# A change to a kernel

A Trainium2 kernel in Tile for eight cores. Each change is traced through the code before it is run; then its result is given, and at the end why.

## The inputs

From the reference program:

~~~python
kernel_name = 'mk_prb_d1_jaxref_r4_14a4fa'
~~~

The reference program's inputs, by name, type and shape, before any split over the cores:

~~~text
L0_attn_x: bfloat16 [1, 4096, 256]
L0_attn_in_proj_w: bfloat16 [1024, 256]
L0_attn_conv_w: bfloat16 [512, 1, 4]
L0_attn_conv_b: bfloat16 [512]
L0_attn_x_proj_w: bfloat16 [544, 512]
L0_attn_dt_proj_w: bfloat16 [512, 512]
L0_attn_dt_proj_b: bfloat16 [512]
L0_attn_A_log: bfloat16 [512, 16]
L0_attn_D: bfloat16 [512]
L0_attn_out_proj_w: bfloat16 [256, 512]
L0_ffn_gate_w: bfloat16 [256, 8]
L0_ffn_w1: bfloat16 [8, 256, 1024]
L0_ffn_w2: bfloat16 [8, 1024, 256]
~~~

## The kernel

This version passes the check below. Lines that stand in the diff are not repeated here, as marked.

~~~python
import concourse.bass as bass
import concourse.tile as tile
from concourse import mybir
from concourse.expressions import smax
BF = mybir.dt.bfloat16
F32 = mybir.dt.float32
ALU = mybir.AluOpType
ACT = mybir.ActivationFunctionType
GROUPS = [list(range(8))]
NCH = 4
# ... lines 11 to 16 stand in the diff
    nc = tc.nc
    x = ins["L0_attn_x"]
    w_in = ins["L0_attn_in_proj_w"]
    w_conv = ins["L0_attn_conv_w"]
    b_conv = ins["L0_attn_conv_b"]
    w_xp = ins["L0_attn_x_proj_w"]
    w_dt = ins["L0_attn_dt_proj_w"]
    b_dt = ins["L0_attn_dt_proj_b"]
    a_log = ins["L0_attn_A_log"]
    d_vec = ins["L0_attn_D"]
    w_out = ins["L0_attn_out_proj_w"]
    w_gate = ins["L0_ffn_gate_w"]
    w1 = ins["L0_ffn_w1"]
    w2 = ins["L0_ffn_w2"]
    out = outs[0]
    pid = nc.partition_id()
    bc_dram = [nc.dram_tensor(f"bc_dram{j}", [32, CT], BF) for j in range(NCH)]
    with (
        tc.sbuf_pool(name="const", bufs=1) as cp,
# ... lines 36 to 168 stand in the diff
        xact = cp.tile([128, 4, NCH, 128], BF, name="xact")
        zs = cp.tile([128, 4, NCH, 128], BF, name="zs")
# ... lines 171 to 205 stand in the diff
            with tc.collective(replica_groups=GROUPS, shared_outs=[rx[:], bc_dram[j][:, :]], sems=2) as cc:
                n = cc.remote_dma_broadcast_einops(bc_dram[j][:, :], bcs[j][:], remote_sem=cc.sems[0],
                                                   repeat="R s t -> S s (R t)")
                cc.wait_inc(cc.sems[0], n, acquire=[bc_dram[j][:, :]])
                n = 0
                for c in range(2):
                    n += cc.remote_dma_broadcast_einops(
# ... lines 213 to 335 stand in the diff
        def stage_c(j):
            gt = wp.tile([128, 4, 128], BF, name="gt", bufs=2)
            nc.vector.tensor_tensor(out=gt[:], in0=y_rx[j][:], in1=zs[:, :, j, :], op=ALU.mult)
            nc.vector.tensor_tensor(out=gt[:], in0=gt[:], in1=dxz[:, :, j, :], op=ALU.add)
# ... lines 340 to 396 stand in the diff
~~~

## The check

Each version is built for the chip and then run in the instruction-level simulator with its race detector on. The run must end, and the outputs must be finite and agree with the reference within bounds. A version can fail by a data race, a semaphore race, a deadlock, NaN or inf, wrong values, a read of memory that it has not written, or a refusal by the build. The simulator fills memory that was never written with NaN and refuses most reads of bytes that still belong to an earlier tile. Tile gives a tile its slot at its first write; tiles of one tag take their slots in the order in which the code first writes them, while other ready work may be reordered; a deadlock over slots is found when the kernel is built.

## Change 1, to the kernel above

~~~diff
--- before.py
+++ after.py
@@ -11,6 +11,7 @@
 CT = 1024
 NPAIR = 8
 NE = 8
+NWARM = 10
 def input_shard_spec():
     return {}
 def kernel(tc, ins, outs):
@@ -36,133 +37,40 @@
         tc.sbuf_pool(name="work", bufs=2) as wp,
         tc.psum_pool(name="psum", bufs=2) as pp,
     ):
-        def pa(shape, dt=F32):
-            return pp.tile(shape, dt, tag="pa", bufs=3, name="pa")
         xt = cp.tile([128, NCH, 256], BF, name="xt")
         xh = cp.tile([12, 256], BF, name="xh")
-        nc.sync.dma_start(out=xt[:, 0, :], in_=x[0, bass.ds(pid * 128, 128), :])
-        nc.sync.dma_start(out=xh[0:3, :], in_=x[0, bass.ds(smax(pid * 128 - 3, 0), 3), :])
-        for j in range(1, NCH):
-            nc.sync.dma_start(out=xh[3 * j:3 * j + 3, :], in_=x[0, bass.ds(pid * 128 + (CT * j - 3), 3), :])
         win_n = wp.tile([128, 8, 256], BF, name="win_n", bufs=1)
-        wiv = w_in[:, :].rearrange("(a p) k -> p a k", p=128)
-        nc.sync.dma_start(out=win_n[:, 0:4, :], in_=wiv[:, 0:4, :])
         cw = cp.tile([128, 4, 4], BF, name="cw")
         cb = cp.tile([128, 4], BF, name="cb")
         dtb = cp.tile([128, 4], BF, name="dtb")
         dv = cp.tile([128, 4], BF, name="dv")
-        nc.sync.dma_start(out=cw[:], in_=w_conv[:, 0, :].rearrange("(a p) k -> p a k", p=128))
         wnat = wp.tile([128, 2, 4, 512], BF, name="wnat", tag="hT", bufs=2)
         wxp_n = wnat[:, 0]
         wdt_n = wnat[:, 1]
         wxb_n = wp.tile([32, 512], BF, name="wxb_n", bufs=1)
-        nc.sync.dma_start(out=wdt_n, in_=w_dt[:, :].rearrange("(a p) k -> p a k", p=128))
-        nc.sync.dma_start(out=wxp_n, in_=w_xp[0:512, :].rearrange("(a p) k -> p a k", p=128))
-        nc.sync.dma_start(out=wxb_n[:], in_=w_xp[512:544, :])
-        nc.sync.dma_start(out=cb[:], in_=b_conv[:].rearrange("(a p) -> p a", p=128))
-        nc.sync.dma_start(out=dtb[:], in_=b_dt[:].rearrange("(a p) -> p a", p=128))
         al = cp.tile([128, 8], BF, name="al")
-        for c in range(2):
-            for a in range(4):
-                nc.sync.dma_start(
-                    out=al[64 * c + 16 * a:64 * c + 16 * a + 16, :],
-                    in_=a_log[bass.ds(pid * 16 + 128 * a, 16), 8 * c:8 * c + 8],
-                )
-        for j in range(1, NCH):
-            nc.sync.dma_start(out=xt[:, j, :], in_=x[0, bass.ds(pid * 128 + CT * j, 128), :])
-        nc.sync.dma_start(out=win_n[:, 4:8, :], in_=wiv[:, 4:8, :])
-        nc.sync.dma_start(out=dv[:], in_=d_vec[:].rearrange("(a p) -> p a", p=128))
         gw = cp.tile([128, 2, NE], BF, name="gw")
-        nc.sync.dma_start(out=gw[:], in_=w_gate[:, :].rearrange("(k p) e -> p k e", p=128))
         wout_n = wp.tile([128, 2, 512], BF, name="wout_n", bufs=1)
-        nc.sync.dma_start(out=wout_n[:], in_=w_out[:, :].rearrange("(a p) k -> p a k", p=128))
         ident = cp.tile([128, 128], BF, name="ident")
-        ones = cp.tile([128, 128], BF, name="ones")
-        nc.vector.memset(ones[:], 1.0)
-        nc.gpsimd.affine_select(out=ident[:], in_=ones[:], pattern=[[-1, 128]], compare_op=ALU.is_equal,
-                                fill=0.0, base=0, channel_multiplier=1)
+        ones = cp.tile([128, 256], BF, name="ones")
         sel = cp.tile([128, 2, 128], BF, name="sel")
-        nc.gpsimd.memset(sel[:], 0.0)
-        for h in range(2):
-            for c in range(2):
-                nc.gpsimd.tensor_copy(sel[64 * c:64 * c + 64, h, 64 * h:64 * h + 64],
-                                      ident[64 * c:64 * c + 64, 64 * c:64 * c + 64])
         hm = cp.tile([12, 8], F32, name="hm")
-        nc.gpsimd.memset(hm[:], 1.0)
-        nc.gpsimd.memset(hm[0:3, 0:1], 0.0)
         mhalf = cp.tile([128, 1], F32, name="mhalf")
-        nc.vector.memset(mhalf[:], -0.5)
         mv = cp.tile([128, NCH, 2], F32, name="mv")
         rstd = cp.tile([128, NCH], F32, name="rstd")
         xn = cp.tile([128, NCH, 256], BF, name="xn")
         xhn = cp.tile([12, 256], BF, name="xhn")
-        def layernorm(src, m_v, r_s, dst, P, mask=None):
-            st = wp.tile([128, 6], F32, name="st", bufs=3)
-            nc.vector.bn_stats(out=st[0:P, :], in_=src)
-            nc.vector.bn_aggr(out=m_v, in_=st[0:P, :])
-            nc.vector.tensor_scalar_add(st[0:P, 0:1], m_v[:, 1:2], 1e-5)
-            nc.gpsimd.tensor_tensor(out=r_s, in0=st[0:P, 0:1], in1=mhalf[0:P, :], op=ALU.pow)
-            if mask is not None:
-                nc.vector.tensor_tensor(out=r_s, in0=r_s, in1=mask, op=ALU.mult)
-            nc.vector.tensor_scalar(out=dst, in0=src, scalar1=m_v[:, 0:1], scalar2=r_s, op0=ALU.subtract, op1=ALU.mult)
         hmv = cp.tile([12, 2], F32, name="hmv")
         hrs = cp.tile([12, 1], F32, name="hrs")
-        layernorm(xt[:, 0, :], mv[:, 0, :], rstd[:, 0:1], xn[:, 0, :], 128)
-        layernorm(xh[:], hmv[:], hrs[:], xhn[:], 12, mask=hm[:, bass.ds(pid, 1)])
         xnT = cp.tile([128, 2, NCH, 131], BF, name="xnT")
-        def transpose_to(dst, src_list, rows=128, eng=None):
-            n = len(src_list)
-            ps = pp.tile([128, n, 128], BF, tag="pa", bufs=3, name="pt")
-            for i, s in enumerate(src_list):
-                nc.tensor.transpose(ps[:, i, 0:rows], s, ident[0:rows, 0:rows])
-            if eng == "act":
-                nc.scalar.copy(out=dst, in_=ps[:, :, 0:rows])
-            else:
-                nc.vector.tensor_copy(dst, ps[:, :, 0:rows])
         winT = cp.tile([128, 2, 1024], BF, name="winT")
-        for k in range(2):
-            transpose_to(winT[:, k, 0:512].rearrange("p (a q) -> p a q", a=4),
-                         [win_n[:, a, 128 * k:128 * k + 128] for a in range(4)], eng="act" if k else None)
-        transpose_to(xnT[:, :, 0, 3:131], [xn[:, 0, 128 * k:128 * k + 128] for k in range(2)])
-        hps = pp.tile([128, 2, 12], BF, tag="pa", bufs=3, name="hps")
-        for k in range(2):
-            nc.tensor.transpose(hps[:, k, :], xhn[:, 128 * k:128 * k + 128], ident[0:12, 0:12])
-        for k in range(2):
-            nc.vector.tensor_copy(xnT[:, k, :, 0:3], hps[:, k, :].rearrange("p (j t) -> p j t", j=NCH))
-        cwf = cp.tile([128, 4, 4], F32, name="cwf")
-        nc.vector.tensor_copy(cwf[:], cw[:])
-        cbf = cp.tile([128, 4], F32, name="cbf")
-        nc.vector.tensor_copy(cbf[:], cb[:])
-        dtbf = cp.tile([128, 4], F32, name="dtbf")
-        nc.vector.tensor_copy(dtbf[:], dtb[:])
-        dvf = cp.tile([128, 4], F32, name="dvf")
-        nc.vector.tensor_copy(dvf[:], dv[:])
         dcw = cp.tile([128, 4, 4, 128], BF, name="dcw")
         dcb = cp.tile([128, 4, 128], BF, name="dcb")
         ddt = cp.tile([128, 4, 128], BF, name="ddt")
-        for a in range(4):
-            for k in range(4):
-                nc.vector.tensor_scalar_mul(dcw[:, a, k, :], ident[:], cwf[:, a, k:k + 1])
-            nc.vector.tensor_scalar_mul(dcb[:, a, :], ident[:], cbf[:, a:a + 1])
-            nc.vector.tensor_scalar_mul(ddt[:, a, :], ident[:], dtbf[:, a:a + 1])
+        dvf = cp.tile([128, 4], F32, name="dvf")
         wdtT = cp.tile([128, 4, 512], BF, name="wdtT")
         wxbT = cp.tile([128, 4, 128], BF, name="wxbT")
         wcT = cp.tile([128, 4, 512], BF, name="wcT")
-        def prep_dt():
-            nc.gpsimd.memset(wxbT[:], 0.0)
-            for k in range(4):
-                transpose_to(wdtT[:, k, :].rearrange("p (a q) -> p a q", a=4),
-                             [wdt_n[:, a, 128 * k:128 * k + 128] for a in range(4)], eng="act" if k % 2 else None)
-            transpose_to(wxbT[:, :, 0:32], [wxb_n[:, 128 * k:128 * k + 128] for k in range(4)], rows=32)
-            for m in range(4):
-                ps = pa([128, 512])
-                for e in range(4):
-                    nc.tensor.matmul(ps[:], lhsT=wxp_n[:, e, 128 * m:128 * m + 128], rhs=wdtT[:, e, :],
-                                     start=(e == 0), stop=(e == 3))
-                if m % 2:
-                    nc.scalar.copy(out=wcT[:, m, :], in_=ps[:])
-                else:
-                    nc.vector.tensor_copy(wcT[:, m, :], ps[:])
         afl = cp.tile([128, 8], F32, name="afl")
         nega = cp.tile([128, 8], F32, name="nega")
         xin = cp.tile([128, 4, NCH, 131], BF, name="xin")
@@ -171,35 +79,160 @@
         tx = [cp.tile([128, 4, 2, 128], BF, name=f"tx{j}") for j in range(NCH)]
         bcs = [cp.tile([32, 128], BF, name=f"bcs{j}") for j in range(NCH)]
         rxs = [None] * NCH
-        def stage_a1(j):
+        xT = cp.tile([128, 2, NCH, 128], BF, name="xT")
+        comb = cp.tile([128, NCH, NE], F32, name="comb")
+        acc = cp.tile([128, NCH, 256], F32, name="acc")
+        woutT = cp.tile([128, 4, 256], BF, name="woutT")
+        dxz = cp.tile([128, 4, NCH, 128], BF, name="dxz")
+        wts = {}
+        hts = {}
+        ats = {}
+        bcb = {}
+        vs = {}
+        gs_ = {}
+        hprev = [None] * NPAIR
+        yps = [None] * NCH
+        y_rx = [None] * NCH
+        def copy(eng, out, in_):
+            if eng == "act":
+                nc.scalar.copy(out=out, in_=in_)
+            else:
+                nc.vector.tensor_copy(out, in_)
+        def h1(shape, dt=F32):
+            return pp.tile(shape, dt, tag="h1", bufs=2, name="h1")
+        def o2(shape, dt=F32):
+            return pp.tile(shape, dt, tag="o2", bufs=2, name="o2")
+        def pa(shape, dt=F32):
+            return pp.tile(shape, dt, tag="pa", bufs=1, name="pa")
+        def loads():
+            wiv = w_in[:, :].rearrange("(a p) k -> p a k", p=128)
+            nc.scalar.dma_start(out=win_n[:, 0:4, :], in_=wiv[:, 0:4, :])
+            nc.sync.dma_start(out=xt[:, 0, :], in_=x[0, bass.ds(pid * 128, 128), :])
+            nc.sync.dma_start(out=xh[0:3, :], in_=x[0, bass.ds(smax(pid * 128 - 3, 0), 3), :])
+            nc.scalar.dma_start(out=wdt_n, in_=w_dt[:, :].rearrange("(a p) k -> p a k", p=128))
+            for j in range(1, NCH):
+                nc.sync.dma_start(out=xh[3 * j:3 * j + 3, :], in_=x[0, bass.ds(pid * 128 + (CT * j - 3), 3), :])
+            nc.scalar.dma_start(out=wxp_n, in_=w_xp[0:512, :].rearrange("(a p) k -> p a k", p=128))
+            nc.sync.dma_start(out=cw[:], in_=w_conv[:, 0, :].rearrange("(a p) k -> p a k", p=128))
+            nc.sync.dma_start(out=cb[:], in_=b_conv[:].rearrange("(a p) -> p a", p=128))
+            nc.sync.dma_start(out=wxb_n[:], in_=w_xp[512:544, :])
+            nc.sync.dma_start(out=dtb[:], in_=b_dt[:].rearrange("(a p) -> p a", p=128))
+            av = a_log[:, :].rearrange("(a t) s -> a t s", a=4)
+            for c in range(2):
+                for a in range(4):
+                    nc.sync.dma_start(out=al[64 * c + 16 * a:64 * c + 16 * a + 16, :],
+                                      in_=a_log[bass.ds(pid * 16 + 128 * a, 16), 8 * c:8 * c + 8])
+            nc.sync.dma_start(out=xt[:, 1:4, :],
+                              in_=x[0, :, :].rearrange("(j t) d -> t j d", j=4)[bass.ds(pid * 128, 128), 1:4, :])
+            nc.sync.dma_start(out=win_n[:, 4:8, :], in_=wiv[:, 4:8, :])
+            nc.sync.dma_start(out=gw[:], in_=w_gate[:, :].rearrange("(k p) e -> p k e", p=128))
+            nc.sync.dma_start(out=dv[:], in_=d_vec[:].rearrange("(a p) -> p a", p=128))
+            nc.sync.dma_start(out=wout_n[:], in_=w_out[:, :].rearrange("(a p) k -> p a k", p=128))
+        def load_w1(e):
+            a1 = wp.tile([128, 2, 1024], BF, name="w1s", bufs=2)
+            nc.sync.dma_start(out=a1[:], in_=w1[e, :, :].rearrange("(k p) f -> p k f", p=128))
+            wts[1, e] = a1
+        def load_w2(e):
+            a2 = wp.tile([128, 8, 256], BF, name="w2s", bufs=2)
+            nc.sync.dma_start(out=a2[:], in_=w2[e, :, :].rearrange("(f p) d -> p f d", p=128))
+            wts[2, e] = a2
+        def constants():
+            nc.vector.memset(ones[:], 1.0)
+            nc.vector.memset(mhalf[:], -0.5)
+            nc.gpsimd.affine_select(out=ident[:], in_=ones[:, 0:128], pattern=[[-1, 128]], compare_op=ALU.is_equal,
+                                    fill=0.0, base=0, channel_multiplier=1)
+            nc.gpsimd.memset(hm[:], 1.0)
+            nc.gpsimd.memset(hm[0:3, 0:1], 0.0)
+            wps = pa([128, 256])
+            for _ in range(NWARM):
+                nc.tensor.matmul(wps[:], lhsT=ones[:, 0:128], rhs=ones[:], start=True, stop=True)
+        def constants2():
+            nc.gpsimd.memset(wxbT[:], 0.0)
+            nc.gpsimd.memset(sel[:], 0.0)
             for h in range(2):
-                ps = pa([128, 2, 131])
+                for c in range(2):
+                    nc.gpsimd.tensor_copy(sel[64 * c:64 * c + 64, h, 64 * h:64 * h + 64],
+                                          ident[64 * c:64 * c + 64, 64 * c:64 * c + 64])
+        def ln_a(src, m_v, r_s, P):
+            st = wp.tile([128, 6], F32, name="st", bufs=5)
+            nc.vector.bn_stats(out=st[0:P, :], in_=src)
+            nc.vector.bn_aggr(out=m_v, in_=st[0:P, :])
+            nc.vector.tensor_scalar_add(st[0:P, 0:1], m_v[:, 1:2], 1e-5)
+            nc.gpsimd.tensor_tensor(out=r_s, in0=st[0:P, 0:1], in1=mhalf[0:P, :], op=ALU.pow)
+        def ln_b(src, m_v, r_s, dst, mask=None):
+            if mask is not None:
+                nc.vector.tensor_tensor(out=r_s, in0=r_s, in1=mask, op=ALU.mult)
+            nc.vector.tensor_scalar(out=dst, in0=src, scalar1=m_v[:, 0:1], scalar2=r_s, op0=ALU.subtract, op1=ALU.mult)
+        def lna(j):
+            ln_a(xt[:, j, :], mv[:, j, :], rstd[:, j:j + 1], 128)
+        def lnb(j):
+            ln_b(xt[:, j, :], mv[:, j, :], rstd[:, j:j + 1], xn[:, j, :])
+        def transpose_to(dst, src_list, pool, rows=128, eng="dve"):
+            n = len(src_list)
+            ps = pool([128, n, 128], BF)
+            for i, s in enumerate(src_list):
+                nc.tensor.transpose(ps[:, i, 0:rows], s, ident[0:rows, 0:rows])
+            copy(eng, dst, ps[:, :, 0:rows])
+        def win_T(k, half, pool, eng):
+            transpose_to(winT[:, k, 512 * half:512 * half + 512].rearrange("p (a q) -> p a q", a=4),
+                         [win_n[:, 4 * half + a, 128 * k:128 * k + 128] for a in range(4)], pool, eng=eng)
+        def xn_T(j, pool, eng):
+            transpose_to(xnT[:, :, j, 3:131], [xn[:, j, 128 * k:128 * k + 128] for k in range(2)], pool, eng=eng)
+        def halo_T(pool):
+            hps = pool([128, 2, 12], BF)
+            for k in range(2):
+                nc.tensor.transpose(hps[:, k, :], xhn[:, 128 * k:128 * k + 128], ident[0:12, 0:12])
+            nc.vector.tensor_copy(xnT[:, :, :, 0:3], hps[:].rearrange("p k (j t) -> p k j t", j=NCH))
+        def diags():
+            idb = ident[:].unsqueeze(1).to_broadcast([128, 16, 128])
+            nc.vector.tensor_tensor(out=dcw[:].rearrange("p a k q -> p (a k) q"), in0=idb,
+                                    in1=cw[:].rearrange("p a k -> p (a k)").unsqueeze(2).to_broadcast([128, 16, 128]),
+                                    op=ALU.mult)
+        def diags2():
+            idb = ident[:].unsqueeze(1).to_broadcast([128, 4, 128])
+            for d, s in ((dcb, cb), (ddt, dtb)):
+                nc.vector.tensor_tensor(out=d[:], in0=idb, in1=s[:].unsqueeze(2).to_broadcast([128, 4, 128]),
+                                        op=ALU.mult)
+        def wdt_T(k, pool, eng):
+            transpose_to(wdtT[:, k, :].rearrange("p (a q) -> p a q", a=4),
+                         [wdt_n[:, a, 128 * k:128 * k + 128] for a in range(4)], pool, eng=eng)
+        def combine(m, pool, eng):
+            ps = pool([128, 512])
+            for e in range(4):
+                nc.tensor.matmul(ps[:], lhsT=wxp_n[:, e, 128 * m:128 * m + 128], rhs=wdtT[:, e, :],
+                                 start=(e == 0), stop=(e == 3))
+            copy(eng, wcT[:, m, :], ps[:])
+        def in_proj(j, pool, engs):
+            for h in range(2):
+                ps = pool([128, 2, 131])
                 for aa in range(2):
                     a = 2 * h + aa
                     for k in range(2):
                         nc.tensor.matmul(ps[:, aa, :], lhsT=winT[:, k, 128 * a:128 * a + 128], rhs=xnT[:, k, j, :],
                                          start=(k == 0), stop=(k == 1))
-                nc.vector.tensor_copy(xin[:, 2 * h:2 * h + 2, j, :], ps[:])
-            ps = pa([128, 4, 128])
+                copy(engs[h], xin[:, 2 * h:2 * h + 2, j, :], ps[:])
+        def conv(j, pool):
+            ps = pool([128, 4, 128])
             for a in range(4):
+                nc.tensor.matmul(ps[:, a, :], lhsT=dcb[:, a, :], rhs=ones[:, 0:128], start=True, stop=False)
                 for k in range(4):
                     nc.tensor.matmul(ps[:, a, :], lhsT=dcw[:, a, k, :], rhs=xin[:, a, j, k:k + 128],
-                                     start=(k == 0), stop=False)
-                nc.tensor.matmul(ps[:, a, :], lhsT=dcb[:, a, :], rhs=ones[:], start=False, stop=True)
+                                     start=False, stop=(k == 3))
             nc.scalar.activation(out=xact[:, :, j, :], in_=ps[:], func=ACT.Silu)
-        def stage_a2(j):
-            ps = pa([128, 4, 128])
+        def bcproj(j, pool, eng):
+            ps2 = pool([128, 128])
+            for m in range(4):
+                nc.tensor.matmul(ps2[:], lhsT=wxbT[:, m, :], rhs=xact[:, m, j, :], start=(m == 0), stop=(m == 3))
+            copy(eng, bcs[j][:], ps2[0:32, :])
+        def delta(j, pool):
+            ps = pool([128, 4, 128])
             for a in range(4):
+                nc.tensor.matmul(ps[:, a, :], lhsT=ddt[:, a, :], rhs=ones[:, 0:128], start=True, stop=False)
                 for m in range(4):
                     nc.tensor.matmul(ps[:, a, :], lhsT=wcT[:, m, 128 * a:128 * a + 128], rhs=xact[:, m, j, :],
-                                     start=(m == 0), stop=False)
-                nc.tensor.matmul(ps[:, a, :], lhsT=ddt[:, a, :], rhs=ones[:], start=False, stop=True)
+                                     start=False, stop=(m == 3))
             nc.scalar.activation(out=tx[j][:, :, 0, :], in_=ps[:], func=ACT.Softplus)
             nc.vector.tensor_tensor(out=tx[j][:, :, 1, :], in0=tx[j][:, :, 0, :], in1=xact[:, :, j, :], op=ALU.mult)
-            ps2 = pa([128, 128])
-            for m in range(4):
-                nc.tensor.matmul(ps2[:], lhsT=wxbT[:, m, :], rhs=xact[:, m, j, :], start=(m == 0), stop=(m == 3))
-            nc.vector.tensor_copy(bcs[j][:], ps2[0:32, :])
         def exchange(j):
             rx = wp.tile([128, 8, 2, 128], BF, name="rx", bufs=2)
             rxs[j] = rx
@@ -213,123 +246,117 @@
                         rx[64 * c:64 * c + 64], tx[j][:], remote_sem=cc.sems[1],
                         rearrange="R (S i) a b t -> S (a i) R b t", sizes=dict(i=16))
                 cc.wait_inc(cc.sems[1], n, acquire=[rx[:]])
-        def stage_z(j):
-            ps = pa([128, 4, 128])
+        def zproj(j, pool):
+            ps = pool([128, 4, 128])
             for a in range(4):
                 for k in range(2):
                     nc.tensor.matmul(ps[:, a, :], lhsT=winT[:, k, 512 + 128 * a:512 + 128 * a + 128],
                                      rhs=xnT[:, k, j, 3:131], start=(k == 0), stop=(k == 1))
             nc.scalar.activation(out=zs[:, :, j, :], in_=ps[:], func=ACT.Silu)
-        hprev = [None] * NPAIR
-        ats = {}
-        def exps(j):
-            for p in range(NPAIR):
-                at = wp.tile([128, CT], F32, name="at", bufs=8)
-                nc.scalar.activation(out=at[:].rearrange("p (r t) -> p r t", r=8), in_=rxs[j][:, :, 0, :],
-                                     func=ACT.Exp, scale=nega[:, p:p + 1])
-                ats[j, p] = at
-        y_rx = [None] * NCH
-        def scan(j):
-            yps = pp.tile([128, 512], F32, tag="y", bufs=1, name="yps")
-            for p in range(NPAIR):
-                bb = wp.tile([128, CT], BF, name="bb", bufs=4)
-                cb_ = wp.tile([128, CT], BF, name="cbt", bufs=4)
-                for c in range(2):
-                    r = 8 * c + p
-                    nc.sync.dma_start(out=bb[64 * c:64 * c + 64, :], in_=bc_dram[j][r, :].partition_broadcast(64))
-                    nc.sync.dma_start(out=cb_[64 * c:64 * c + 64, :],
-                                      in_=bc_dram[j][16 + r, :].partition_broadcast(64))
-                v = wp.tile([128, CT], BF, name="v", bufs=3)
-                ve = nc.gpsimd if p % 8 != 0 else nc.vector
-                ve.tensor_tensor(out=v[:].rearrange("p (r t) -> p r t", r=8), in0=rxs[j][:, :, 1, :],
-                                 in1=bb[:].rearrange("p (r t) -> p r t", r=8), op=ALU.mult)
-                h = wp.tile([128, CT], BF, name="h", bufs=10)
-                init = 0.0 if j == 0 else hprev[p][:, CT - 1:CT]
-                nc.vector.tensor_tensor_scan(out=h[:], data0=ats[j, p][:], data1=v[:], initial=init,
-                                             op0=ALU.mult, op1=ALU.add)
-                hprev[p] = h
-                g = wp.tile([128, CT], BF, name="g", bufs=3)
-                ge = nc.gpsimd if p % 4 == 2 else nc.vector
-                ge.tensor_tensor(out=g[:], in0=h[:], in1=cb_[:], op=ALU.mult)
-                for hh in range(2):
-                    nc.tensor.matmul(yps[:], lhsT=sel[:, hh, :], rhs=g[:, 512 * hh:512 * hh + 512],
-                                     start=(p == 0 and hh == 0), stop=(p == NPAIR - 1 and hh == 1))
+        def exp_(j, p):
+            at = wp.tile([128, CT], F32, name="at", bufs=8)
+            nc.scalar.activation(out=at[:].rearrange("p (r t) -> p r t", r=8), in_=rxs[j][:, :, 0, :],
+                                 func=ACT.Exp, scale=nega[:, p:p + 1])
+            ats[j, p] = at
+        def bcast(i):
+            j, p = divmod(i, NPAIR)
+            t = wp.tile([128, 2, CT], BF, name="bcb", bufs=4)
+            for c in range(2):
+                for m in range(2):
+                    r = 16 * m + 8 * c + p
+                    nc.sync.dma_start(out=t[64 * c:64 * c + 64, m, :], in_=bc_dram[j][r, :].partition_broadcast(64))
+            bcb[i] = t
+        def vmul(i, eng):
+            j, p = divmod(i, NPAIR)
+            v = wp.tile([128, CT], BF, name="v", bufs=3)
+            eng.tensor_tensor(out=v[:].rearrange("p (r t) -> p r t", r=8), in0=rxs[j][:, :, 1, :],
+                              in1=bcb[i][:, 0, :].rearrange("p (r t) -> p r t", r=8), op=ALU.mult)
+            vs[i] = v
+        def scan(i):
+            j, p = divmod(i, NPAIR)
+            h = wp.tile([128, CT], BF, name="h", bufs=10)
+            init = 0.0 if j == 0 else hprev[p][:, CT - 1:CT]
+            nc.vector.tensor_tensor_scan(out=h[:], data0=ats[j, p][:], data1=vs[i][:], initial=init,
+                                         op0=ALU.mult, op1=ALU.add)
+            hprev[p] = h
+        def gmul(i, eng):
+            p = i % NPAIR
+            g = wp.tile([128, CT], BF, name="g", bufs=3)
+            eng.tensor_tensor(out=g[:], in0=hprev[p][:], in1=bcb[i][:, 1, :], op=ALU.mult)
+            gs_[i] = g
+        def ymm(i, first, last):
+            j = i // NPAIR
+            if first:
+                yps[j] = pp.tile([128, 512], F32, tag="y", bufs=1, name="yps")
+            for hh in range(2):
+                nc.tensor.matmul(yps[j][:], lhsT=sel[:, hh, :], rhs=gs_[i][:, 512 * hh:512 * hh + 512],
+                                 start=(first and hh == 0), stop=(last and hh == 1))
+        ytxs = {}
+        def yevac(j, engs):
             ytx = wp.tile([64, CT], BF, name="ytx", bufs=2)
             for hh in range(2):
-                nc.vector.tensor_copy(ytx[:, 512 * hh:512 * hh + 512], yps[64 * hh:64 * hh + 64, :])
+                copy(engs[hh], ytx[:, 512 * hh:512 * hh + 512], yps[j][64 * hh:64 * hh + 64, :])
+            ytxs[j] = ytx
+        def ysend(j):
             yr = cp.tile([128, 4, 128], BF, name=f"yr{j}")
             y_rx[j] = yr
             with tc.collective(replica_groups=GROUPS, shared_outs=[yr[:]], sems=1) as cc:
-                n = cc.remote_dma_broadcast_einops(yr[:], ytx[:], remote_sem=cc.sems[0],
+                n = cc.remote_dma_broadcast_einops(yr[:], ytxs[j][:], remote_sem=cc.sems[0],
                                                    rearrange="R (a i) (S t) -> S (R i) a t", sizes=dict(i=16))
                 cc.wait_inc(cc.sems[0], n, acquire=[yr[:]])
-        xT = cp.tile([128, 2, NCH, 128], BF, name="xT")
-        comb = cp.tile([128, NCH, NE], F32, name="comb")
-        acc = cp.tile([128, NCH, 256], F32, name="acc")
-        def gating():
+        lo = wp.tile([128, NCH, NE], F32, name="lo", bufs=1)
+        mk = wp.tile([128, NCH, NE], F32, name="mk", bufs=1)
+        def gating_a(pool, eng):
             for j in range(NCH):
-                transpose_to(xT[:, :, j, :], [xt[:, j, 128 * k:128 * k + 128] for k in range(2)])
-            gs = pa([128, NE])
+                transpose_to(xT[:, :, j, :], [xt[:, j, 128 * k:128 * k + 128] for k in range(2)], pool, eng=eng)
+        def gating_b(pool):
+            lg = pool([128, NCH + 1, NE])
             for k in range(2):
-                nc.tensor.matmul(gs[:], lhsT=ones[:], rhs=gw[:, k, :], start=(k == 0), stop=(k == 1))
-            gss = wp.tile([128, NE], F32, name="gss", bufs=1)
-            nc.vector.tensor_copy(gss[:], gs[:])
-            lg = pa([128, NCH, NE])
+                nc.tensor.matmul(lg[:, NCH, :], lhsT=ones[:, 0:128], rhs=gw[:, k, :], start=(k == 0), stop=(k == 1))
             for j in range(NCH):
                 for k in range(2):
                     nc.tensor.matmul(lg[:, j, :], lhsT=xT[:, k, j, :], rhs=gw[:, k, :], start=(k == 0), stop=(k == 1))
-            nm = wp.tile([128, NCH], F32, name="nm", bufs=1)
-            nc.vector.tensor_scalar_mul(nm[:], mv[:, :, 0], -1.0)
-            lo = wp.tile([128, NCH, NE], F32, name="lo", bufs=1)
             m8 = wp.tile([128, NCH, 8], F32, name="m8", bufs=1)
-            mk = wp.tile([128, NCH, NE], F32, name="mk", bufs=1)
+            bc = [128, NCH, NE]
+            nc.vector.tensor_tensor(out=lo[:], in0=lg[:, NCH:NCH + 1, :].to_broadcast(bc),
+                                    in1=mv[:, :, 0:1].to_broadcast(bc), op=ALU.mult)
+            nc.vector.tensor_tensor(out=lo[:], in0=lg[:, 0:NCH, :], in1=lo[:], op=ALU.subtract)
+            nc.vector.tensor_tensor(out=lo[:], in0=lo[:], in1=rstd[:].unsqueeze(2).to_broadcast(bc), op=ALU.mult)
+            for j in range(NCH):
+                nc.vector.max(out=m8[:, j, :], in_=lo[:, j, :])
+            nc.vector.tensor_tensor(out=mk[:], in0=lo[:], in1=m8[:, :, 1:2].to_broadcast(bc), op=ALU.is_ge)
+            nc.vector.tensor_tensor(out=lo[:], in0=lo[:], in1=m8[:, :, 0:1].to_broadcast(bc), op=ALU.subtract)
+        def gating_c():
+            bc = [128, NCH, NE]
             sm = wp.tile([128, NCH], F32, name="sm", bufs=1)
-            for j in range(NCH):
-                nc.vector.scalar_tensor_tensor(out=lo[:, j, :], in0=gss[:], scalar=nm[:, j:j + 1], in1=lg[:, j, :],
-                                               op0=ALU.mult, op1=ALU.add)
-                nc.vector.tensor_scalar_mul(lo[:, j, :], lo[:, j, :], rstd[:, j:j + 1])
-                nc.vector.max(out=m8[:, j, :], in_=lo[:, j, :])
-                nc.vector.tensor_scalar(out=mk[:, j, :], in0=lo[:, j, :], scalar1=m8[:, j, 1:2], scalar2=None,
-                                        op0=ALU.is_ge)
-                nc.vector.tensor_scalar(out=lo[:, j, :], in0=lo[:, j, :], scalar1=m8[:, j, 0:1], scalar2=None,
-                                        op0=ALU.subtract)
             nc.scalar.activation(out=lo[:], in_=lo[:], func=ACT.Exp)
             nc.vector.tensor_tensor(out=lo[:], in0=lo[:], in1=mk[:], op=ALU.mult)
             nc.vector.reduce_sum(out=sm[:], in_=lo[:], axis=mybir.AxisListType.X)
             nc.vector.reciprocal(out=sm[:], in_=sm[:])
-            for j in range(NCH):
-                nc.vector.tensor_scalar_mul(comb[:, j, :], lo[:, j, :], sm[:, j:j + 1])
-        wts = {}
-        def load_expert(e):
-            a1 = wp.tile([128, 2, 1024], BF, name="w1s", bufs=2)
-            a2 = wp.tile([128, 8, 256], BF, name="w2s", bufs=2)
-            nc.sync.dma_start(out=a1[:], in_=w1[e, :, :].rearrange("(k p) f -> p k f", p=128))
-            nc.sync.dma_start(out=a2[:], in_=w2[e, :, :].rearrange("(f p) d -> p f d", p=128))
-            wts[e] = (a1, a2)
-        def expert(e):
-            a1, a2 = wts[e]
-            hT = wp.tile([128, 8, 512], BF, name="hT", tag="hT", bufs=2)
+            nc.vector.tensor_tensor(out=comb[:], in0=lo[:], in1=sm[:].unsqueeze(2).to_broadcast(bc), op=ALU.mult)
+        def unit_h(e, q):
+            if q == 0:
+                hts[e] = wp.tile([128, 8, 512], BF, name="hT", tag="hT", bufs=2)
+            ps = h1([128, 2, 512])
+            for f2 in range(2):
+                f = 2 * q + f2
+                for k in range(2):
+                    nc.tensor.matmul(ps[:, f2, :], lhsT=wts[1, e][:, k, 128 * f:128 * f + 128], rhs=xnT[:, k, :, 3:131],
+                                     start=(k == 0), stop=(k == 1))
+            nc.scalar.activation(out=hts[e][:, 2 * q:2 * q + 2, :], in_=ps[:], func=ACT.Gelu_apprx_tanh)
+        def unit_o(e, j):
+            ps = o2([128, 256])
             for f in range(8):
-                ps = pp.tile([128, NCH, 128], F32, tag="h1", bufs=2, name="h1")
-                for k in range(2):
-                    nc.tensor.matmul(ps[:], lhsT=a1[:, k, 128 * f:128 * f + 128], rhs=xnT[:, k, :, 3:131],
-                                     start=(k == 0), stop=(k == 1))
-                nc.scalar.activation(out=hT[:, f, :].rearrange("p (j t) -> p j t", j=NCH), in_=ps[:],
-                                     func=ACT.Gelu_apprx_tanh)
-            for j in range(NCH):
-                ps = pp.tile([128, 256], F32, tag="o2", bufs=2, name="o2")
-                for f in range(8):
-                    nc.tensor.matmul(ps[:], lhsT=hT[:, f, 128 * j:128 * j + 128], rhs=a2[:, f, :],
-                                     start=(f == 0), stop=(f == 7))
-                prev = xt[:, j, :] if e == 0 else acc[:, j, :]
-                nc.vector.scalar_tensor_tensor(out=acc[:, j, :], in0=ps[:], scalar=comb[:, j, e:e + 1], in1=prev,
-                                               op0=ALU.mult, op1=ALU.add)
-        woutT = cp.tile([128, 4, 256], BF, name="woutT")
-        dxz = cp.tile([128, 4, NCH, 128], BF, name="dxz")
-        def prep_out():
+                nc.tensor.matmul(ps[:], lhsT=hts[e][:, f, 128 * j:128 * j + 128], rhs=wts[2, e][:, f, :],
+                                 start=(f == 0), stop=(f == 7))
+            prev = xt[:, j, :] if e == 0 else acc[:, j, :]
+            nc.vector.scalar_tensor_tensor(out=acc[:, j, :], in0=ps[:], scalar=comb[:, j, e:e + 1], in1=prev,
+                                           op0=ALU.mult, op1=ALU.add)
+        def prep_out(pool, eng):
             for k in range(4):
                 transpose_to(woutT[:, k, :].rearrange("p (a q) -> p a q", a=2),
-                             [wout_n[:, a, 128 * k:128 * k + 128] for a in range(2)])
+                             [wout_n[:, a, 128 * k:128 * k + 128] for a in range(2)], pool, eng=eng)
+        def prep_dxz():
             for a in range(4):
                 nc.vector.scalar_tensor_tensor(out=dxz[:, a, :, :], in0=xact[:, a, :, :], scalar=dvf[:, a:a + 1],
                                                in1=zs[:, a, :, :], op0=ALU.mult, op1=ALU.mult)
@@ -340,57 +367,129 @@
             ps = pa([128, 256])
             for a in range(4):
                 nc.tensor.matmul(ps[:], lhsT=gt[:, a, :], rhs=woutT[:, a, :], start=(a == 0), stop=(a == 3))
+            nc.vector.tensor_tensor(out=acc[:, j, :], in0=ps[:], in1=acc[:, j, :], op=ALU.add)
+        def final(j):
             otx = wp.tile([128, 256], BF, name="otx", bufs=2)
-            nc.vector.tensor_tensor(out=otx[:], in0=ps[:], in1=acc[:, j, :], op=ALU.add)
+            nc.scalar.copy(out=otx[:], in_=acc[:, j, :])
             orx = wp.tile([128, 8, 256], BF, name="orx", bufs=2)
             with tc.collective(replica_groups=GROUPS, shared_outs=[orx[:]], sems=1) as cc:
                 n = cc.remote_dma_broadcast_einops(orx[:], otx[:], remote_sem=cc.sems[0], repeat="R p d -> S p R d")
                 cc.wait_inc(cc.sems[0], n, acquire=[orx[:]])
             nc.sync.dma_start(out=out[0, CT * j:CT * j + CT, :].rearrange("(r p) d -> p r d", p=128), in_=orx[:])
-        with tc.manual_schedule(engines={mybir.EngineType.Activation}):
+        V, P_ = nc.vector, nc.gpsimd
+        with tc.manual_schedule():
+            loads()
+            constants()
+            lna(0)
+            ln_a(xh[:], hmv[:], hrs[:], 12)
+            lnb(0)
+            ln_b(xh[:], hmv[:], hrs[:], xhn[:], mask=hm[:, bass.ds(pid, 1)])
+            constants2()
+            win_T(0, 0, o2, "act")
+            win_T(1, 0, o2, "act")
+            xn_T(0, h1, "dve")
+            halo_T(h1)
+            for k in range(4):
+                wdt_T(k, o2, "act")
+            diags()
+            in_proj(0, h1, ("dve", "dve"))
+            diags2()
+            combine(0, o2, "act")
+            combine(1, o2, "dve")
+            conv(0, h1)
+            transpose_to(wxbT[:, :, 0:32], [wxb_n[:, 128 * k:128 * k + 128] for k in range(4)], pa, rows=32)
+            combine(2, o2, "dve")
+            combine(3, o2, "dve")
+            bcproj(0, pa, "dve")
+            delta(0, h1)
+            exchange(0)
             nc.scalar.activation(out=afl[:], in_=al[:], func=ACT.Exp)
             nc.vector.tensor_scalar_mul(nega[:], afl[:], -1.0)
-            prep_dt()
-            stage_a1(0)
-            stage_a2(0)
-            exchange(0)
-            exps(0)
+            load_w1(0)
+            load_w2(0)
+            nc.vector.tensor_copy(dvf[:], dv[:])
             for j in range(1, NCH):
-                layernorm(xt[:, j, :], mv[:, j, :], rstd[:, j:j + 1], xn[:, j, :], 128)
-                transpose_to(xnT[:, :, j, 3:131], [xn[:, j, 128 * k:128 * k + 128] for k in range(2)])
-            for k in range(2):
-                transpose_to(winT[:, k, 512:1024].rearrange("p (a q) -> p a q", a=4),
-                             [win_n[:, 4 + a, 128 * k:128 * k + 128] for a in range(4)])
-            gating()
+                lna(j)
             for j in range(1, NCH):
-                stage_a1(j)
+                lnb(j)
+                xn_T(j, o2, "dve")
+            for j in (1, 2):
+                in_proj(j, h1, ("dve", "dve"))
+                conv(j, h1)
+            gating_a(o2, "dve")
+            for i in range(3):
+                bcast(i)
+            for p in range(NPAIR):
+                exp_(0, p)
+            gating_b(pa)
+            vmul(0, V)
+            vmul(1, V)
+            F = {}
+            def at(i, *fs):
+                F.setdefault(i, []).extend(fs)
+            L = lambda f, *a: (lambda: f(*a))
+            at(0, L(gating_c), L(in_proj, 3, h1, ("dve", "dve")), L(conv, 3, h1))
+            at(1, L(win_T, 0, 1, o2, "dve"), L(win_T, 1, 1, o2, "dve"))
+            at(2, L(zproj, 0, h1), L(zproj, 1, h1))
+            at(3, L(zproj, 2, h1), L(zproj, 3, h1))
+            at(3, L(bcproj, 1, pa, "dve"), L(delta, 1, h1))
+            at(4, L(bcproj, 2, pa, "dve"), L(delta, 2, h1), L(bcproj, 3, pa, "dve"), L(delta, 3, h1))
+            at(4, L(exchange, 1), L(load_w1, 1), L(load_w2, 1))
+            at(5, L(unit_h, 0, 0), L(unit_h, 0, 1))
+            at(6, L(unit_h, 0, 2), L(unit_h, 0, 3), L(prep_out, o2, "dve"))
+            at(7, *[L(exp_, 1, p) for p in range(6)])
+            at(7, L(unit_o, 0, 0), L(unit_o, 0, 1))
+            at(8, L(unit_o, 0, 2), L(unit_o, 0, 3), L(load_w1, 2), L(load_w2, 2), L(prep_dxz))
+            sched = [(8, (1, 2)), (16, (3, 4)), (24, (5, 6, 7))]
+            for b, es in sched:
+                j = b // 8
+                at(b, L(exp_, j, 6), L(exp_, j, 7))
+                at(b + 1, L(yevac, j - 1, ("act", "act")), L(ysend, j - 1))
+                if j < 3:
+                    at(b + 2, L(exchange, j + 1))
+                hu = [(e, q) for e in es for q in range(4)]
+                e0, e1 = es[0], es[1]
+                for k in range(4):
+                    at(b + 1 + k, L(unit_h, *hu[2 * k]), L(unit_h, *hu[2 * k + 1]))
+                ou = [(e, q) for e in es[:2] for q in range(4)]
+                for k in range(4):
+                    at(b + 5 + k, L(unit_o, *ou[2 * k]), L(unit_o, *ou[2 * k + 1]))
+                for n, e in enumerate((es[1] + 1, es[1] + 2)):
+                    if e < NE:
+                        at(b + 5 + n, L(load_w1, e))
+                        at(b + 7 + 2 * n, L(load_w2, e))
+                if j < 3:
+                    at(b + 6, *[L(exp_, j + 1, p) for p in range(3)])
+                    at(b + 7, *[L(exp_, j + 1, p) for p in range(3, 6)])
+            pend = []
+            gpool = (2, 5)
+            for i in range(32):
+                j, p = divmod(i, NPAIR)
+                if i + 3 < 32:
+                    bcast(i + 3)
+                if i + 2 < 32:
+                    vmul(i + 2, P_)
+                scan(i)
+                gp = p in gpool
+                gmul(i, P_ if gp else V)
+                pend.append((i + (2 if gp else 1), i))
+                rdy = sorted(t for t in pend if t[0] <= i)
+                if rdy:
+                    pend = [t for t in pend if t[0] > i]
+                    for _, q in rdy:
+                        ymm(q, q % 8 == 0, q % 8 == 7)
+                for f in F.get(i, []):
+                    f()
+            ymm(31, False, True)
+            yevac(3, ("act", "dve"))
+            ysend(3)
+            for i in sorted(k for k in F if k >= 32):
+                for f in F[i]:
+                    f()
+            for q in range(4):
+                unit_h(7, q)
+            for q in range(4):
+                unit_o(7, q)
             for j in range(NCH):
-                stage_z(j)
-            for j in range(1, NCH):
-                stage_a2(j)
-            load_expert(0)
-            scan(0)
-            exchange(1)
-            load_expert(1)
-            expert(0)
-            exps(1)
-            prep_out()
-            scan(1)
-            exchange(2)
-            for e in (1, 2):
-                load_expert(e + 1)
-                expert(e)
-            exps(2)
-            scan(2)
-            exchange(3)
-            for e in (3, 4, 5):
-                load_expert(e + 1)
-                expert(e)
-            exps(3)
-            load_expert(7)
-            for e in (6, 7):
-                expert(e)
-            for j in range(NCH - 1):
                 stage_c(j)
-            scan(3)
-            stage_c(3)
+                final(j)
~~~

### Trace

1. The diff, in order.
 - `NWARM = 10` is added, and loads move into `loads()`, two queues sharing them.
 - `ones` widens to 256 columns; `cwf`, `cbf` and `dtbf` go, and the diagonals use broadcast operands.
 - PSUM tags become `h1` (2), `o2` (2), `pa` (1) and `y` (1); `h1` tiles reach [128, 2, 512].
 - Layernorm, conv, delta and gating are split. `bb` and `cbt` merge into `bcb`. The scan becomes `vmul`, `scan`, `gmul` and `ymm`.
 - Evacuation becomes `yevac` and `ysend`; experts become `unit_h` and `unit_o`; the tail becomes `stage_c` and `final`.
 - `manual_schedule()` now names no engine set, and a table `F` places the side work.

2. PSUM space. The largest `h1` tile has 2*512*4 = 4096 bytes, two banks, so two slots take 4. `o2` takes 2 ([128, 512] F32 is 2048 bytes), `pa` 1 and `y` 1. The sum is 8, the bank count the Trainium skill gives. In `unit_h` each `ps[:, f2, :]` is one full bank, so no matmul crosses a bank. SBUF hardly moves: `bcb` is 4*4096 bytes, as were `bb` plus `cbt`.

3. Accumulation groups. `conv` opens with `lhsT=dcb[:, a, :] ... start=True, stop=False`, then four taps, with stop at k=3. Group a is finished before group a+1's start clears the bank's bits, and cleared bits leave data in place. `delta`, `in_proj`, `zproj` and `gating_b` (column NCH first) also run their groups one after another. Nothing is lost.

4. First writes in the preamble.
 - `xh` rows 0:3 and 3:12 are all loaded, as is `xt[:, 1:4]`: x viewed as t, j, d with t=1024, rows pid*128 on, j 1..3.
 - `halo_T` fills columns 0:3 of `xnT` for all j before `in_proj(0)`.
 - `wxbT` is zeroed in `constants2` and its first 32 columns filled before `bcproj(0)`.
 - All four `wdt_T` calls precede `combine`, and all four `combine` calls precede `delta(0)`.
 - `dvf` is copied before the loop and read at F[8]. `winT`'s second half is written at F[1] and read by `zproj` at F[2] and F[3].
 - `st` has 5 slots for 5 calls. Every read has its writer.

5. Broadcast operands. `diags` multiplies ident [128, 16, 128] (step 0 on 16) by `cw` with step 0 on 128, both SBUF at partition 0. One factor is 0 or 1, so the bf16 products are exact. In `gating_b` each instruction reads PSUM through one input only (`lg`), the other being `mv` or `lo`. The logit is (x.g - mean*sum g)*rstd, as before. Pool receives only SBUF operands in `vmul` and `gmul`.

6. Slot rotation in the scan loop, trip i.
 - `bcast(i + 3)` with 4 slots reuses that of i-1, whose `gmul` was issued at trip i-1.
 - `vmul(i + 2)` with 3 slots reuses i-1, read by `scan(i-1)`.
 - `h` has 10 slots: `scan(i)` reuses i-10, last read by `scan(i-2)` as initial.
 - `g` has 3: `gmul(i)` reuses i-3, whose `ymm` is issued at i-1 at the latest.
 - `at` has 8: `exp_(1, 0..5)` at F[7] follow scans 0..5, and 6 and 7 at F[8] follow scans 6 and 7; block 2 at 14, 15 and 16 follows scans 8..15.
 - All reuses point backwards.

7. Order of `ymm`. p=2 is ready at i+2 together with p=3, sorted by index; p=5 is ready at trip 7 beside p=6; p=7 is ready at trip 8; the next block's p=0 at trip 9. So start lands on q=8 and stop on q=7 or 15. At i=31 the pending 29 and 30 go out, then `ymm(31, False, True)`. Each group has 16 matmuls, none missing.

8. Does `y` with one slot lock up? `ymm(8)` runs at trip 9, before F[9] calls `yevac(0)`, so the new tile's first write precedes the old tile's last read in the code.
 - On the tensor queue `ymm(8)` waits until yps[0] is released, which depends on the two ScalarE copies.
 - Those need `ymm(7)`, issued at trip 8, and a free `ytx` slot.
 - ScalarE work ahead of them is F[7]/F[8] exps (needing scans up to 7 and rx1) and earlier activations. None needs the tensor queue beyond `ymm(8)`.
 - The vector queue feeding those scans also needs only earlier matmuls.
 - At b=16 and 24, F[17] and F[25] begin with `load_w2`, a sync-queue DMA, then `yevac`; the same holds.
 - The release depends on all accessors, so the old sum is read before it is overwritten. There is a stall but no cycle.

9. Exchanges. `exchange(1)` at 4 precedes `bcast(8)` at 5 and `vmul(8)` at 6. `exchange(2)` at 10 takes rx0's slot, whose last reader is `vmul(7)` at 5. `exchange(3)` at 18 takes rx1's, last read by `vmul(15)` at 13. `tx[3]` and `bcs[3]` are written at F[4]. Each core has the same order, and each send depends only on earlier work. Separate `cc.sems` serve the two buffers of each exchange.

10. Experts.
 - hT(1) takes `wnat`'s slot, idle by then. hT(2) at 11 follows `unit_o(0,*)` at 7 and 8; hT(3) at 17 follows unit_o(1) at 13 and 14; hT(4) at 19 follows unit_o(2) at 15 and 16.
 - Weights: w1(3) at 13 after unit_h(1) at 9 and 10; w2(3) at 15 after unit_o(1); w2(4) at 17 after unit_o(2). Last: w1(7) at 29, w2(7) at 31 after unit_o(5) at 29 and 30.
 - F[32] holds the last two `unit_o(6)` calls, run after the loop, then expert 7. All eight contribute once.
 - `unit_h` writes a [128, 512] output from a rhs of 4 x 128: 512 columns both ways.

11. `yevac(3, ("act", "dve"))` reads one bank from two engines, but partitions 0:64 and 64:128 are different quadrants, which the Trainium skill says do not collide. `stage_c` adds into `acc` after expert 7, and `final` casts to bf16. The warm-up tile is written by matmuls from `ones`, never read, and released.

12. Weighing. The riskiest new access is the first `ymm` of a block into the single `y` slot ahead of `yevac` in the code; it is closed by `at(b + 1, L(yevac, j - 1, ("act", "act")), ...)`, whose copies wait on nothing behind that matmul. A remaining doubt is the builder's treatment of that inversion and of the unlike matmul shapes. No printed line leads to a failure, so the forecast is a pass.

Verdict before the run: it passes the check (chance of passing: 66 in 100).

### Result

The version passed the check.

## Why change 1 passed

A near version produced NaN or inf:

~~~text
concourse.bass_interp.WorkerFailure: Worker process crashed during simulation: 1 (exit code 1), 2 (exit code 1), 3 (exit code 1), 4 (exit code 1), 5 (exit code 1), 6 (exit code 1), 7 (exit code 1), 8 (exit code 1)
Worker 1 raised bass_rust.NonfiniteError: bc_dram1 has 65536 nan elements, 100%
(The other workers' errors are in this exception's `raised`, and on stderr.)
~~~

From that version to this one:

~~~diff
--- before.py
+++ after.py
@@ -435,5 +435,5 @@
             at(3, L(bcproj, 1, pa, "dve"), L(delta, 1, h1))
             at(4, L(bcproj, 2, pa, "dve"), L(delta, 2, h1), L(bcproj, 3, pa, "dve"), L(delta, 3, h1))
-            at(5, L(exchange, 1), L(load_w1, 1), L(load_w2, 1))
+            at(4, L(exchange, 1), L(load_w1, 1), L(load_w2, 1))
             at(5, L(unit_h, 0, 0), L(unit_h, 0, 1))
             at(6, L(unit_h, 0, 2), L(unit_h, 0, 3), L(prep_out, o2, "dve"))
~~~

The easiest place to break is the first read of a chunk's `bc_dram`. Trip i runs `bcast(i + 3)` before `for f in F.get(i, []): f()`. `divmod(8, 8)` is (1, 0), so trip 5 is the first to read `bc_dram[1]`, before anything in F[5]. `exchange(1)` is the only writer of that DRAM.

The passing line is `at(4, L(exchange, 1), L(load_w1, 1), L(load_w2, 1))`. The exchange then stands at the end of trip 4, and `cc.wait_inc(cc.sems[0], n, acquire=[bc_dram[j][:, :]])` covers `bcast(8)`.

By the settled tool rule, of this core's accesses of an acquired buffer only the later ones wait for the count. With the near version's `at(5, ...)`, `bcast(8)` preceded that declaration and read unwritten memory, filled with NaN. The message names `bc_dram1`, 100% NaN. Its 65536 is not the size of the buffer, since [32, 1024] is 32768 elements; it equals the 64 x 1024 elements that one `bc_dram[j][r, :].partition_broadcast(64)` read covers, which fits the broadcast read as the failing access.

Later chunks have more room: `exchange(2)` at 10 against `bcast(16)` at 13, and `exchange(3)` at 18 against `bcast(24)` at 21. The inputs are also in time: `bcs[1]` and `tx[1]` are filled in F[3]. The stale read on a chip is not run.

The trace in hindsight. The forecast was right. Step 9 decided it: "`exchange(1)` at 4 precedes `bcast(8)` at 5", exactly the order whose reversal the near run punished. It did not spell out that F[i] runs after the broadcast of trip i, which leaves no spare trip. Step 12 gave the riskiest place to the single `y` slot instead; that order is real (`ymm(8)` at trip 9 before `yevac(0)` in F[9]). The pass settles its open doubts for the build and the simulator: the slot inversion makes no cycle, and the unlike matmul shapes are accepted.

To carry over. When a rewrite spreads a pipeline over a per-trip table, check for each chunk that the exchange declaring the acquire comes before the first prefetched read, counting both the prefetch distance and whether table entries run before or after it within the trip.
